# A change to a kernel

A Trainium2 kernel in raw Bass. Each change is traced through the code before it is run; then its result is given, and at the end why.

## The inputs

The reference program's inputs, by name, type and shape:

~~~text
x: float32 [64, 128, 128]
adj: float32 [64, 128, 128]
L0_gnn_w_se: float32 [3, 128]
L0_gnn_b_se: float32 [3]
L0_gnn_conv1_w: float32 [128, 128, 1]
L0_gnn_bn1_g: float32 [128]
L0_gnn_bn1_b: float32 [128]
L0_gnn_bn1_m: float32 [128]
L0_gnn_bn1_v: float32 [128]
L0_gnn_conv2_w: float32 [128, 128, 17]
L0_gnn_bn2_g: float32 [128]
L0_gnn_bn2_b: float32 [128]
L0_gnn_bn2_m: float32 [128]
L0_gnn_bn2_v: float32 [128]
L0_gnn_w_msg: float32 [128, 128]
L0_gnn_b_msg: float32 [128]
L0_gnn_w_ih: float32 [384, 256]
L0_gnn_b_ih: float32 [384]
L0_gnn_w_hh: float32 [384, 128]
L0_gnn_b_hh: float32 [384]
L1_gnn_weight: float32 [128, 128]
L1_gnn_bias: float32 [128]
~~~

## The kernel

This version passes the check below. Lines that stand in the diff are not repeated here, as marked.

~~~python
import concourse.bass as bass
from concourse import mybir
from contextlib import ExitStack
F32 = mybir.dt.float32
F32R = mybir.dt.float32r
ALU = mybir.AluOpType
ACT = mybir.ActivationFunctionType
B, N, D = 64, 128, 128
GG = 4
W = GG * N
NG = B // GG
TAPS = 17
PAD = TAPS // 2
EPS = 1e-5
SE = 9
# ... lines 16 to 22 stand in the diff
        def sb(name, shape, dt=F32):
            return ctx.enter_context(nc.sbuf_tensor(name, shape, dt))
        def pb(name):
            return ctx.enter_context(nc.psum_tensor(name, [128, 512], F32))
        def sem(name):
            return ctx.enter_context(nc.semaphore(name))
        x_all = sb("x_all", [128, B * D])
        adj_all = sb("adj_all", [128, B * N])
        vec = sb("vec", [128, NV])
# ... lines 32 to 41 stand in the diff
        w_msg = early[:, 2 * D:3 * D]
        w_l1 = late[:, 0:D]
        msg_bias = late[:, D:D + W]
        l1_bias = late[:, D + W:D + 2 * W]
        neg_half = sb("neg_half", [128, GG])
        bn_var = sb("bn_var", [128, 2])
        bn_rs = sb("bn_rs", [128, 2])
# ... lines 49 to 54 stand in the diff
        st1 = sb("st1", [128, GG, 6])
        mv1 = sb("mv1", [128, GG, 2])
        ve1 = sb("ve1", [128, GG])
        rs1 = sb("rs1", [128, GG])
        hn = sb("hn", [128, W])
        hT = [sb(f"hT{i}", [128, W]) for i in range(2)]
# ... lines 61 to 69 stand in the diff
        right = sb("right", [SE, W])
        expd = sb("expd", [128, W])
        attT = sb("attT", [128, W])
        msg_t = sb("msg_t", [128, W])
# ... lines 74 to 90 stand in the diff
        st2 = sb("st2", [128, GG, 6])
        mv2 = sb("mv2", [128, GG, 2])
        ve2 = sb("ve2", [128, GG])
        rs2 = sb("rs2", [128, GG])
        hn2 = sb("hn2", [128, W])
        h2 = sb("h2", [128, W])
        uT = sb("uT", [128, W])
# ... lines 98 to 104 stand in the diff
        vec_loaded, early_loaded, conv_loaded, gate_loaded, late_loaded = map(
            sem, ("vec_loaded", "early_loaded", "conv_loaded", "gate_loaded", "late_loaded"))
        stored = sem("stored")
        waits_carried = [sem(f"waits_carried_{e}") for e in ("dve", "pool")]
# ... lines 109 to 128 stand in the diff
        def have(eng, s, n):
            if not isinstance(n, int) or n > 0:
                eng.wait_ge(s, n)
        def carry(eng):
            eng.sem_inc(waits_carried[eng is nc.gpsimd], 1)
        def steps(eng, step, first=-2):
            for t in range(first, 2):
                step(t, t // 2, t % 2)
            with eng.Fori(1, NG // 2 - 1) as u:
                step(2 * u, u, 0)
                step(2 * u + 1, u, 1)
            for t in range(NG - 2, NG + 1):
                step(t, t // 2, t % 2)
        def live(t, k=0):
            return not isinstance(t, int) or 0 <= t + k < NG
        def cols(g):
            return bass.ds(g * W, W)
        def graph(g, j):
            return bass.ds(g * W + j * N, N)
        def loaded(eng, pair, u, par, k):
            eng.wait_ge(pair[(par + k) % 2], 16 * (u + (par + k) // 2 + 1))
        block = ctx.enter_context(nc.Block())
        @block.sync
        def _(sp):
# ... lines 153 to 160 stand in the diff
                loaded(sp, adj_loaded, u, par, 2)
                sp.dma_start(x_all[:, cols(t + 4)], x_in[:, cols(t + 4)]).then_inc(x_loaded[par], 16)
                sp.dma_start(adj_all[:, cols(t + 4)], adj_in[:, cols(t + 4)]).then_inc(adj_loaded[par], 16)
            def step(t, u, par):
                if live(t, 4) and not (isinstance(t, int) and t + 4 < 2):
                    load(t, u, par)
                if live(t, -1):
                    sp.wait_ge(out_set, t)
# ... lines 169 to 174 stand in the diff
            for t in range(NG - 4, NG + 1):
                step(t, t // 2, t % 2)
            sp.wait_ge(stored, 16 * NG)
        @block.tensor
        def _(pe):
            def split_product(acc, w_hi, w_lo, m_hi, m_lo, start, stop):
# ... lines 181 to 191 stand in the diff
                return split_product(acc[:], gate_hi[:, w], gate_lo[:, w], m_hi[:], m_lo[:], start, stop)
# ... lines 193 to 198 stand in the diff
                    have(pe, hn_set, a + 1)
                    have(pe, nlo_set, a)
                    for j in range(GG):
                        last = pe.transpose(pF[:, j * N:(j + 1) * N], hn[:, j * N:(j + 1) * N], ident[:])
# ... lines 203 to 225 stand in the diff
                        have(pe, c1_set, a + 1)
                    for j in range(GG):
                        last = pe.transpose(pH[:, j * N:(j + 1) * N], oT[:, j * N:(j + 1) * N], ident[:])
                    last.then_inc(o_placed, 1)
                if live(t, 1):
                    have(pe, sy_set, a + 1)
                    for j in range(GG):
                        last = pe.matmul(pF[:, j * N:(j + 1) * N], hT[other][:, j * N:(j + 1) * N], w_msg,
# ... lines 234 to 240 stand in the diff
                    for j in range(GG):
                        last = pe.matmul(pF[:, j * N:(j + 1) * N], left[:, j * N:(j + 1) * N],
                                         right[:, j * N:(j + 1) * N], start=True, stop=True)
                    last.then_inc(dist_done, 1)
                if live(t):
                    if isinstance(t, int) and t == 0:
                        pe.wait_ge(gate_split, 1)
                    have(pe, v_set, g)
                    have(pe, tz_set, g)
                    gate_part(pN, 2, 2, h_hi[par], h_lo[par], True, True)
                    gate_part(pR, 2, 0, h_hi[par], h_lo[par], True, False)
                    gate_part(pZ, 2, 1, h_hi[par], h_lo[par], True, False)
                    have(pe, nlo_set, g + 1)
                    gate_part(pR, 1, 0, n_hi[par], n_lo[par], False, False)
                    gate_part(pZ, 1, 1, n_hi[par], n_lo[par], False, False)
                    gate_part(pI, 1, 2, n_hi[par], n_lo[par], True, False)
                if live(t, -1):
                    have(pe, h2_set, d + 1)
                    for j in range(GG):
                        last = pe.matmul(pH[:, j * N:(j + 1) * N], h2[:, j * N:(j + 1) * N],
                                         adj_all[:, graph(d, j)], start=True, stop=True)
                    last.then_inc(uT_done, 1)
                if live(t):
                    have(pe, xclo_set, g + 1)
                    gate_part(pR, 0, 0, xc_hi, xc_lo, False, True)
                    gate_part(pZ, 0, 1, xc_hi, xc_lo, False, True)
                    gate_part(pI, 0, 2, xc_hi, xc_lo, False, True).then_inc(gates_done, 1)
                if live(t, 1):
                    have(pe, att_set, a + 1)
                    have(pe, msg_set, a + 1)
                    for j in range(GG):
                        last = pe.matmul(pF[:, j * N:(j + 1) * N], msg[:, j * N:(j + 1) * N],
                                         attT[:, j * N:(j + 1) * N], start=True, stop=True)
                    last.then_inc(nmp_done, 1)
                if live(t, -1):
                    have(pe, uT_set, d + 1)
                    if isinstance(t, int) and t == 1:
                        pe.wait_ge(late_loaded, 16)
                    for j in range(GG):
                        last = pe.matmul(pH[:, j * N:(j + 1) * N], uT[:, j * N:(j + 1) * N], w_l1,
                                         start=True, stop=True)
                    last.then_inc(l1_done, 1)
            steps(pe, step)
        @block.scalar
        def _(act):
            act.dma_start(vec[:], vec_in).then_inc(vec_loaded, 16)
            act.dma_start(adj_all[:, 0:W], adj_in[:, 0:W]).then_inc(adj_loaded[0], 16)
            act.dma_start(adj_all[:, W:2 * W], adj_in[:, W:2 * W]).then_inc(adj_loaded[1], 16)
            act.dma_start(late[:], late_in).then_inc(late_loaded, 16)
            act.wait_ge(vecs_set, 1)
# ... lines 291 to 318 stand in the diff
                    act.activation(h2[:], hn2[:], ACT.Relu).then_inc(h2_set, 1)
                if live(t, 1):
                    have(act, dist_done, a + 1)
                    have(act, att_set, a)
                    act.activation(expd[:], pF[:], ACT.Exp, scale=-1.0).then_inc(exp_set, 1)
                if live(t, -1):
# ... lines 325 to 333 stand in the diff
            dve.memset(neg_half[:], -0.5).then_inc(half_set, 1)
            dve.wait_ge(vec_loaded, 16)
            dve.tensor_scalar(bn_var[:, 0:1], vec[:, V_V1:V_V1 + 1], EPS, None, ALU.add)
            dve.tensor_scalar(bn_var[:, 1:2], vec[:, V_V2:V_V2 + 1], EPS, None, ALU.add).then_inc(var_set, 1)
            dve.tensor_tensor(rz_s[:], vec[:, V_IR:V_IZ + 1], vec[:, V_HR:V_HZ + 1], ALU.add).then_inc(rzs_set, 1)
            dve.wait_ge(bnrs_set, 1)
            dve.tensor_tensor(bn_a[:, 0:1], bn_rs[:, 0:1], vec[:, V_G1:V_G1 + 1], ALU.mult)
            dve.tensor_tensor(bn_a[:, 1:2], bn_rs[:, 1:2], vec[:, V_G2:V_G2 + 1], ALU.mult).then_inc(bna_set, 1)
            dve.wait_ge(bna_set, 1)
            dve.tensor_tensor(bn_t[:, 0:1], bn_a[:, 0:1], vec[:, V_M1:V_M1 + 1], ALU.mult)
            dve.tensor_tensor(bn_t[:, 1:2], bn_a[:, 1:2], vec[:, V_M2:V_M2 + 1], ALU.mult).then_inc(bnt_set, 1)
            dve.wait_ge(bnt_set, 1)
            dve.tensor_tensor(bn_b[:, 0:1], vec[:, V_B1:V_B1 + 1], bn_t[:, 0:1], ALU.subtract)
# ... lines 347 to 360 stand in the diff
                loaded(dve, x_loaded, u, par, 2)
                for j in range(GG):
                    last = dve.bn_stats(st1[:, j, :], x_all[:, graph(b, j)])
                last.then_inc(st1_set, 1)
                have(dve, st1_set, b + 1)
                carry(dve)
                for j in range(GG):
                    last = dve.bn_aggr(mv1[:, j, :], st1[:, j, :])
                last.then_inc(mv1_set, 1)
                have(dve, mv1_set, b + 1)
                dve.tensor_scalar(ve1[:], mv1[:, :, 1], EPS, None, ALU.add).then_inc(ve1_set, 1)
            def apply1(t):
                b = t + 2
                have(dve, rs1_set, b + 1)
                have(dve, hT_placed, b)
                for j in range(GG):
                    last = dve.tensor_scalar(hn[:, j * N:(j + 1) * N], x_all[:, graph(b, j)], mv1[:, j, 0:1],
                                             rs1[:, j:j + 1], ALU.subtract, ALU.mult)
                last.then_inc(hn_set, 1)
# ... lines 380 to 395 stand in the diff
                    apply1(t)
# ... lines 397 to 415 stand in the diff
                    last.then_inc(st2_set, 1)
                    have(dve, st2_set, d + 1)
                    carry(dve)
                    for j in range(GG):
                        last = dve.bn_aggr(mv2[:, j, :], st2[:, j, :])
                    last.then_inc(mv2_set, 1)
                    have(dve, mv2_set, d + 1)
                    dve.tensor_scalar(ve2[:], mv2[:, :, 1], EPS, None, ALU.add).then_inc(ve2_set, 1)
                if live(t, 1):
                    if isinstance(t, int) and t == -1:
                        dve.wait_ge(late_loaded, 16)
                    have(dve, msg_done, a + 1)
                    have(dve, msg_set, a)
                    dve.tensor_tensor(msg_t[:], pF[:], msg_bias, ALU.add).then_inc(msgt_set, 1)
                if live(t, -1):
                    have(dve, rs2_set, d + 1)
                    have(dve, h2_set, d)
                    for j in range(GG):
                        last = dve.tensor_scalar(hn2[:, j * N:(j + 1) * N], x1[:, j * N:(j + 1) * N],
# ... lines 435 to 443 stand in the diff
                    dve.tensor_scalar(xc_hi[:], ct[:], 0.0, None, ALU.max).then_inc(xchi_set, 1)
                    have(dve, xchi_set, g + 1)
                    dve.scalar_tensor_tensor(xc_lo[:], ct[:], 0.0, xc_hi[:].bitcast(F32), ALU.max, ALU.subtract)\
                       .then_inc(xclo_set, 1)
                if live(t, 1):
                    loaded(dve, adj_loaded, u, par, 1)
                    have(dve, exp_set, a + 1)
                    have(dve, nmp_done, a)
                    dve.tensor_tensor(attT[:], expd[:], adj_all[:, cols(a)], ALU.mult).then_inc(att_set, 1)
# ... lines 453 to 467 stand in the diff
            pool.memset(ident[:], 0.0).then_inc(ident_zero, 1)
            pool.wait_ge(ident_zero, 1)
            pool.affine_select(out=ident[:], in_=ident[:], compare_op=ALU.not_equal, fill=1.0, base=0,
                               pattern=[[-1, 128]], channel_multiplier=1).then_inc(ident_set, 1)
            pool.wait_ge(half_set, 1)
            pool.wait_ge(var_set, 1)
# ... lines 474 to 522 stand in the diff
                    pool.tensor_tensor(x1b[:], x1[:], l1_bias, ALU.add).then_inc(x1b_set, 1)
            steps(pool, step)
def kernel(**inputs):
    import numpy as np
    import concourse.bacc as bacc
    from concourse.bass_utils import run_bass_kernel_spmd
    p = {k: np.asarray(v) for k, v in inputs.items()}
    f = {k.removeprefix("L0_gnn_"): v for k, v in p.items()}
    one, zero = np.ones(3, np.float32), np.zeros(3, np.float32)
    gap = np.zeros(SE2 - SE, np.float32)
    tail = np.zeros(128 - SE2 - SE, np.float32)
    b_se, w_se = f["b_se"], f["w_se"].T
    zw = np.zeros((D, 3), np.float32)
    se_x = np.concatenate([b_se, b_se, one, gap, b_se, one, b_se, tail])
    se_t = np.concatenate([one, b_se, one, gap, -2 * one, one, b_se, tail])
    se_a = np.concatenate([zero, one, zero, gap, zero, zero, one, tail])
    w_s = np.concatenate([w_se, w_se, zw, np.zeros((D, SE2 - SE), np.float32), w_se, zw, w_se,
                          np.zeros((D, 128 - SE2 - SE), np.float32)], axis=1)
    vec = np.stack([f["bn1_g"], f["bn1_b"], f["bn1_m"], f["bn1_v"], f["bn2_g"], f["bn2_b"], f["bn2_m"], f["bn2_v"],
                    *f["b_ih"].reshape(3, D), *f["b_hh"].reshape(3, D), se_x, se_t, se_a], axis=1)
    rows = lambda b: np.broadcast_to(np.tile(b, GG), (128, W))
    arrays = {
        "x_in": p["x"].transpose(1, 0, 2).reshape(N, B * D),
# ... lines 546 to 552 stand in the diff
    arrays = {k: np.ascontiguousarray(a) for k, a in arrays.items()}
    nc = bacc.Bacc("TRN2", target_bir_lowering=False, num_devices=1)
    args = [nc.dram_tensor(k, a.shape, F32, kind="ExternalInput").ap() for k, a in arrays.items()]
    out = nc.dram_tensor("out", (N, B * D), F32, kind="ExternalOutput").ap()
    gnn_kernel(nc, *args, out)
    r = run_bass_kernel_spmd(nc, [arrays], core_ids=[0])
    return r.results[0]["out"].reshape(N, B, D).transpose(1, 0, 2)
~~~

## The check

Each version is built for the chip and then run in the instruction-level simulator with its race detector on. The run must end, and the outputs must be finite and agree with the reference within bounds. A version can fail by a data race, a semaphore race, a deadlock, NaN or inf, wrong values, a read of memory that it has not written, or a refusal by the build. The simulator fills memory that was never written with NaN and refuses most reads of bytes that still belong to an earlier tile. The race detector takes semaphore waits and drains, with what follows from them, as order. Queue order serves between TensorE's matmuls and transposes, except in the row-tile case below; on another engine it does not order a compute instruction's write after an earlier compute instruction's read, whatever the distance. It also counts as data races, when nothing orders them, two engines on one PSUM bank and 32-partition quadrant, reads included; two matmuls from different row tiles of one tiling mode into one bank and quadrant; and two Pool instructions in which different Q7 cores both read or both write the same 16 partitions, the cores being counted from each operand's start partition. A wait on an engine's compute instruction covers its earlier compute instructions. Most reads of SBUF or PSUM bytes last written under another tensor's name are refused, padding included.

## Change 1, to the kernel above

~~~diff
--- before.py
+++ after.py
@@ -16,7 +16,11 @@
 SE2 = 32
 V_G1, V_B1, V_M1, V_V1, V_G2, V_B2, V_M2, V_V2, V_IR, V_IZ, V_IN, V_HR, V_HZ, V_HN, V_SX, V_ST, V_SA = range(17)
 NV = 17
-CHUNKS = ((0, 5), (5, 9), (9, 13), (13, 17))
+HALF = N // 2
+TE, TO = (TAPS + 1) // 2, TAPS // 2
+HA = HALF + 2
+PW = HALF + TE + 2
+PE0, PO0 = PAD // 2, PAD // 2 + 1
 def gnn_kernel(nc, x_in, adj_in, vec_in, early_in, conv_in, gate_in, late_in, out):
     ctx = ExitStack()
     with ctx:
@@ -32,10 +36,10 @@
         early = sb("early", [128, 3 * D])
         early_hi = sb("early_hi", [128, 2 * D], F32R)
         early_lo = sb("early_lo", [128, 2 * D], F32R)
-        conv = sb("conv", [128, TAPS * D])
-        conv_hi = sb("conv_hi", [128, TAPS * D], F32R)
-        conv_lo = sb("conv_lo", [128, TAPS * D], F32R)
-        gate = conv[:, 0:9 * D]
+        conv = x_all[:, B * D - (TAPS + TO) * D:]
+        conv_hi = sb("conv_hi", [128, (TAPS + TO) * D], F32R)
+        conv_lo = sb("conv_lo", [128, (TAPS + TO) * D], F32R)
+        gate = x_all[:, B * D - (TAPS + TO + 9) * D:B * D - (TAPS + TO) * D]
         gate_hi = sb("gate_hi", [128, 9 * D], F32R)
         gate_lo = sb("gate_lo", [128, 9 * D], F32R)
         late = sb("late", [128, D + 2 * W])
@@ -49,6 +53,7 @@
         bn_a = sb("bn_a", [128, 2])
         bn_t = sb("bn_t", [128, 2])
         bn_b = sb("bn_b", [128, 2])
+        neg_a2 = sb("neg_a2", [128, 1])
         rz_s = sb("rz_s", [128, 2])
         rz_b = sb("rz_b", [128, 2])
         hn_b = sb("hn_b", [128, 1])
@@ -61,9 +66,9 @@
         hTb = [sb(f"hTb{i}", [128, W]) for i in range(2)]
         h_hi = [sb(f"h_hi{i}", [128, W], F32R) for i in range(2)]
         h_lo = [sb(f"h_lo{i}", [128, W], F32R) for i in range(2)]
-        c1 = sb("c1", [128, GG, N])
-        c1_hi = [sb(f"c1_hi{i}", [128, GG, N + 2 * PAD], F32R) for i in range(2)]
-        c1_lo = [sb(f"c1_lo{i}", [128, GG, N + 2 * PAD], F32R) for i in range(2)]
+        c1 = sb("c1", [128, 3, GG, PW])
+        c1_hi = [sb(f"c1_hi{i}", [128, 3, GG, PW], F32R) for i in range(2)]
+        c1_lo = [sb(f"c1_lo{i}", [128, 3, GG, PW], F32R) for i in range(2)]
         sx = sb("sx", [SE2 + SE, W])
         sy = sb("sy", [SE2 + SE, W])
         left = sb("left", [SE, W])
@@ -74,17 +79,21 @@
         msg = sb("msg", [128, W])
         n_hi = [sb(f"n_hi{i}", [128, W], F32R) for i in range(2)]
         n_lo = [sb(f"n_lo{i}", [128, W], F32R) for i in range(2)]
+        A2 = sb("A2", [128, GG, HA])
+        base_e = sb("base_e", [128, GG, HALF])
+        base_o = sb("base_o", [128, GG, HALF])
+        odd = sb("odd", [128, GG, HALF])
         ct = sb("ct", [128, W])
         xc_hi = sb("xc_hi", [128, W], F32R)
         xc_lo = sb("xc_lo", [128, W], F32R)
         tr = sb("tr", [128, W])
         tz = sb("tz", [128, W])
         ghn = sb("ghn", [128, W])
-        u = sb("u", [128, W])
+        rh = sb("rh", [128, W])
         v = sb("v", [128, W])
         nn = sb("nn", [128, W])
-        dif = sb("dif", [128, W])
-        zw = sb("zw", [128, W])
+        zh = sb("zh", [128, W])
+        zn = sb("zn", [128, W])
         oT = sb("oT", [128, W])
         x1 = sb("x1", [128, W])
         x1b = sb("x1b", [128, W])
@@ -98,7 +107,7 @@
         ident = sb("ident", [128, 128])
         pF = pb("pF")
         pH = pb("pH")
-        pC = pb("pC")
+        pA, pBC = pb("pA"), pb("pBC")
         pR, pZ, pI, pN = pb("pR"), pb("pZ"), pb("pI"), pb("pN")
         x_loaded = [sem(f"x_loaded{i}") for i in range(2)]
         adj_loaded = [sem(f"adj_loaded{i}") for i in range(2)]
@@ -109,20 +118,22 @@
         half_set, var_set, bnrs_set, bna_set, bnt_set, bnb_set, rzs_set, vecs_set = map(
             sem, ("half_set", "var_set", "bnrs_set", "bna_set", "bnt_set", "bnb_set", "rzs_set", "vecs_set"))
         ident_zero, ident_set, pads_set = map(sem, ("ident_zero", "ident_set", "pads_set"))
-        early_rounded, early_split, conv_rounded, conv_split, gate_rounded, gate_split = map(
-            sem, ("early_rounded", "early_split", "conv_rounded", "conv_split", "gate_rounded", "gate_split"))
+        early_rounded, early_split, conv_rounded, conv_split, sum_set, gate_rounded, gate_split = map(
+            sem, ("early_rounded", "early_split", "conv_rounded", "conv_split", "sum_set", "gate_rounded", "gate_split"))
         st1_set, mv1_set, ve1_set, rs1_set, hn_set = map(sem, ("st1_set", "mv1_set", "ve1_set", "rs1_set", "hn_set"))
         hT_placed, hT_set, hhi_set, hlo_set, hTb_set = map(
             sem, ("hT_placed", "hT_set", "hhi_set", "hlo_set", "hTb_set"))
-        conv1_done, c1_set, c1hi_set, c1lo_set = map(sem, ("conv1_done", "c1_set", "c1hi_set", "c1lo_set"))
+        conv1_done, c1_set, c1sum_set, c1hi_set, c1lo_set = map(
+            sem, ("conv1_done", "c1_set", "c1sum_set", "c1hi_set", "c1lo_set"))
         s_done, sy_set, lr_set = map(sem, ("s_done", "sy_set", "lr_set"))
         dist_done, exp_set, att_set = map(sem, ("dist_done", "exp_set", "att_set"))
         msg_done, msgt_set, msg_set = map(sem, ("msg_done", "msgt_set", "msg_set"))
         nmp_done, nhi_set, nlo_set = map(sem, ("nmp_done", "nhi_set", "nlo_set"))
-        conv2_done, ct_set, xchi_set, xclo_set = map(sem, ("conv2_done", "ct_set", "xchi_set", "xclo_set"))
+        convA_done, A2_set, base_set, conv2_done, odd_set, ct_set, xchi_set, xclo_set = map(
+            sem, ("convA_done", "A2_set", "base_set", "conv2_done", "odd_set", "ct_set", "xchi_set", "xclo_set"))
         gates_done = sem("gates_done")
-        ghn_set, tz_set, u_set, v_set, nn_set, dif_set, zw_set, oT_set = map(
-            sem, ("ghn_set", "tz_set", "u_set", "v_set", "nn_set", "dif_set", "zw_set", "oT_set"))
+        ghn_set, tz_set, u_set, v_set, nn_set, zh_set, zn_set, oT_set = map(
+            sem, ("ghn_set", "tz_set", "u_set", "v_set", "nn_set", "zh_set", "zn_set", "oT_set"))
         o_placed, x1_set, st2_set, mv2_set, ve2_set, rs2_set, hn2_set, h2_set, x1b_set = map(
             sem, ("o_placed", "x1_set", "st2_set", "mv2_set", "ve2_set", "rs2_set", "hn2_set", "h2_set", "x1b_set"))
         uT_done, uT_set, l1_done, out_set = map(sem, ("uT_done", "uT_set", "l1_done", "out_set"))
@@ -153,8 +164,7 @@
             sp.dma_start(x_all[:, 0:W], x_in[:, 0:W]).then_inc(x_loaded[0], 16)
             sp.dma_start(early[:], early_in).then_inc(early_loaded, 16)
             sp.dma_start(x_all[:, W:2 * W], x_in[:, W:2 * W]).then_inc(x_loaded[1], 16)
-            sp.dma_start(conv[:], conv_in).then_inc(conv_loaded, 16)
-            sp.wait_ge(conv_split, 1)
+            sp.dma_start(conv[:, 0:TAPS * D], conv_in).then_inc(conv_loaded, 16)
             sp.dma_start(gate, gate_in).then_inc(gate_loaded, 16)
             def load(t, u, par):
                 loaded(sp, x_loaded, u, par, 2)
@@ -169,6 +179,7 @@
                     sp.dma_start(out[:, cols(t - 1)], x_all[:, cols(t - 1)]).then_inc(stored, 16)
             for t in range(-2, 2):
                 step(t, t // 2, t % 2)
+            sp.wait_ge(gate_split, 1)
             with sp.Fori(1, NG // 2 - 2) as u:
                 step(2 * u, u, 0)
                 step(2 * u + 1, u, 1)
@@ -181,11 +192,16 @@
                 pe.matmul(acc, w_hi, m_hi, start=start, stop=False)
                 pe.matmul(acc, w_hi, m_lo, start=False, stop=False)
                 return pe.matmul(acc, w_lo, m_hi, start=False, stop=stop)
-            def conv2_taps(par, lo, hi):
+            def conv2_taps(par, product, lo, hi):
+                taps = TO if product == 1 else TE
+                acc = (pA[:, 0:GG * HA], pBC[:, 0:W // 2], pBC[:, W // 2:W])[product]
+                start, width = ((0, HA), (1, HALF), (1, HALF))[product]
                 for k in range(lo, hi):
-                    last = split_product(pC[:], conv_hi[:, k * D:(k + 1) * D], conv_lo[:, k * D:(k + 1) * D],
-                                         c1_hi[par][:, :, k:k + N], c1_lo[par][:, :, k:k + N],
-                                         start=k == 0, stop=k == TAPS - 1)
+                    w = k if product == 0 or k == TO and product == 2 else (TE + k if product == 1 else TAPS + k)
+                    last = split_product(acc, conv_hi[:, w * D:(w + 1) * D], conv_lo[:, w * D:(w + 1) * D],
+                                         c1_hi[par][:, product, :, start + k:start + k + width],
+                                         c1_lo[par][:, product, :, start + k:start + k + width],
+                                         start=k == 0, stop=k == taps - 1)
                 return last
             def gate_part(acc, part, which, m_hi, m_lo, start, stop):
                 w = slice((3 * part + which) * D, (3 * part + which + 1) * D)
@@ -193,6 +209,12 @@
             def step(t, u, par):
                 a, g, d = t + 1, t, t - 1
                 other = 1 - par
+                if live(t):
+                    if isinstance(t, int) and t == 0:
+                        pe.wait_ge(conv_split, 1)
+                    have(pe, c1lo_set, g + 1)
+                    have(pe, A2_set, g)
+                    conv2_taps(par, 0, 0, TE).then_inc(convA_done, 1)
                 if live(t, 1):
                     if isinstance(t, int) and t == -1:
                         pe.wait_ge(ident_set, 1)
@@ -203,23 +225,22 @@
                     last.then_inc(hT_placed, 1)
                 if live(t):
                     if isinstance(t, int) and t == 0:
-                        pe.wait_ge(conv_split, 1)
-                        pe.wait_ge(pads_set, 1)
-                    have(pe, c1lo_set, g + 1)
+                        pe.wait_ge(conv_split, 2)
                     have(pe, ct_set, g)
-                    conv2_taps(par, *CHUNKS[0])
-                    conv2_taps(par, *CHUNKS[1])
+                    conv2_taps(par, 1, 0, TO)
                 if live(t, 1):
                     if isinstance(t, int) and t == -1:
                         pe.wait_ge(early_split, 1)
                     have(pe, hlo_set, a + 1)
+                    split_product(pF[:], early_hi[:, D:2 * D], early_lo[:, D:2 * D], h_hi[other][:], h_lo[other][:],
+                                  True, True).then_inc(s_done, 1)
                     have(pe, out_set, a - 2)
                     split_product(pH[:], early_hi[:, 0:D], early_lo[:, 0:D], h_hi[other][:], h_lo[other][:],
                                   True, True).then_inc(conv1_done, 1)
-                    split_product(pF[:], early_hi[:, D:2 * D], early_lo[:, D:2 * D], h_hi[other][:], h_lo[other][:],
-                                  True, True).then_inc(s_done, 1)
-                if live(t):
-                    conv2_taps(par, *CHUNKS[2])
+                if live(t):
+                    if isinstance(t, int) and t == 0:
+                        pe.wait_ge(conv_split, 3)
+                    conv2_taps(par, 2, 0, 4)
                 if live(t, -1):
                     have(pe, oT_set, d + 1)
                     if live(t, 1):
@@ -234,7 +255,7 @@
                                          start=True, stop=True)
                     last.then_inc(msg_done, 1)
                 if live(t):
-                    conv2_taps(par, *CHUNKS[3]).then_inc(conv2_done, 1)
+                    conv2_taps(par, 2, 4, TE).then_inc(conv2_done, 1)
                 if live(t, 1):
                     have(pe, lr_set, a + 1)
                     have(pe, msgt_set, a + 1)
@@ -291,28 +312,33 @@
             def step(t, u, par):
                 a, g, d = t + 1, t, t - 1
                 other = 1 - par
-                if live(t, -1):
-                    have(act, gates_done, d + 1)
-                    act.activation(tr[:], pR[:], ACT.Tanh, bias=rz_b[:, 0:1], scale=0.5)
-                    act.activation(ghn[:], pN[:], ACT.Identity, bias=hn_b[:, 0:1], scale=0.5).then_inc(ghn_set, 1)
-                    have(act, oT_set, d)
-                    act.activation(tz[:], pZ[:], ACT.Tanh, bias=rz_b[:, 1:2], scale=0.5).then_inc(tz_set, 1)
-                    have(act, v_set, d + 1)
-                    act.activation(nn[:], v[:], ACT.Tanh, bias=vec[:, V_IN:V_IN + 1], scale=1.0).then_inc(nn_set, 1)
+                if live(t):
+                    have(act, convA_done, g + 1)
+                    have(act, base_set, g)
+                    act.activation(A2[:].rearrange("p g m -> p (g m)"), pA[:, 0:GG * HA], ACT.Identity, bias=0.0,
+                                   scale=bn_a[:, 1:2]).then_inc(A2_set, 1)
                 if live(t, 1):
                     have(act, hT_placed, a + 1)
-                    have(act, dif_set, a - 1)
+                    have(act, zh_set, a - 1)
                     act.activation(hT[other][:], pF[:], ACT.Relu).then_inc(hT_set, 1)
-                    have(act, conv1_done, a + 1)
-                    have(act, c1lo_set, a)
-                    act.activation(c1[:].rearrange("p g n -> p (g n)"), pH[:], ACT.Relu, bias=bn_b[:, 0:1],
-                                   scale=bn_a[:, 0:1]).then_inc(c1_set, 1)
                     have(act, s_done, a + 1)
                     have(act, lr_set, a)
                     act.activation(sx[:], pF[0:SE2 + SE, :], ACT.Identity, bias=vec[0:SE2 + SE, V_SX:V_SX + 1],
                                    scale=1.0)
                     act.activation(sy[:], pF[0:SE2 + SE, :], ACT.Identity, bias=vec[0:SE2 + SE, V_ST:V_ST + 1],
                                    scale=vec[0:SE2 + SE, V_SA:V_SA + 1]).then_inc(sy_set, 1)
+                    if isinstance(t, int) and t == -1:
+                        act.wait_ge(pads_set, 1)
+                    have(act, conv1_done, a + 1)
+                    have(act, c1lo_set, a)
+                    nodes = pH[:].rearrange("p (g m two) -> p g m two", g=GG, two=2)
+                    act.activation(c1[:, 0, :, PE0:PE0 + HALF], nodes[:, :, :, 0], ACT.Relu, bias=bn_b[:, 0:1],
+                                   scale=bn_a[:, 0:1])
+                    act.activation(c1[:, 1, :, PO0:PO0 + HALF], nodes[:, :, :, 1], ACT.Relu, bias=bn_b[:, 0:1],
+                                   scale=bn_a[:, 0:1]).then_inc(c1_set, 1)
+                    have(act, msgt_set, a + 1)
+                    have(act, nmp_done, a)
+                    act.activation(msg[:], msg_t[:], ACT.Relu).then_inc(msg_set, 1)
                 if live(t, -1):
                     have(act, hn2_set, d + 1)
                     have(act, uT_done, d)
@@ -325,9 +351,18 @@
                     have(act, uT_done, d + 1)
                     have(act, l1_done, d)
                     act.activation(uT[:], pH[:], ACT.Copy).then_inc(uT_set, 1)
+                if live(t):
+                    have(act, gates_done, g + 1)
+                    act.activation(tr[:], pR[:], ACT.Tanh, bias=rz_b[:, 0:1], scale=0.5)
+                    act.activation(ghn[:], pN[:], ACT.Identity, bias=hn_b[:, 0:1], scale=0.5).then_inc(ghn_set, 1)
+                    have(act, oT_set, g)
+                    act.activation(tz[:], pZ[:], ACT.Tanh, bias=rz_b[:, 1:2], scale=0.5).then_inc(tz_set, 1)
                 if live(t, 1):
                     have(act, nmp_done, a + 1)
                     act.activation(n_hi[other][:], pF[:], ACT.Copy).then_inc(nhi_set, 1)
+                if live(t):
+                    have(act, v_set, g + 1)
+                    act.activation(nn[:], v[:], ACT.Tanh, bias=vec[:, V_IN:V_IN + 1], scale=1.0).then_inc(nn_set, 1)
             steps(act, step)
         @block.vector
         def _(dve):
@@ -347,14 +382,12 @@
             dve.tensor_tensor(bn_b[:, 1:2], vec[:, V_B2:V_B2 + 1], bn_t[:, 1:2], ALU.subtract)
             dve.wait_ge(rzs_set, 1)
             dve.tensor_scalar(rz_b[:], rz_s[:], 0.5, None, ALU.mult)
+            dve.tensor_scalar(neg_a2[:], bn_a[:, 1:2], -1.0, None, ALU.mult)
             dve.tensor_scalar(hn_b[:], vec[:, V_HN:V_HN + 1], 0.5, None, ALU.mult).then_inc(vecs_set, 1)
-            for buf in (*c1_hi, *c1_lo):
-                dve.memset(buf[:, :, 0:PAD].bitcast(F32), 0.0)
-                last = dve.memset(buf[:, :, PAD + N:2 * PAD + N].bitcast(F32), 0.0)
-            last.then_inc(pads_set, 1)
-            def split(whole, hi, lo, rounded, done):
+            dve.memset(c1[:], 0.0).then_inc(pads_set, 1)
+            def split(whole, hi, lo, rounded, done, n=1):
                 dve.tensor_copy(hi, whole).then_inc(rounded, 1)
-                dve.wait_ge(rounded, 1)
+                dve.wait_ge(rounded, n)
                 dve.tensor_tensor(lo, whole, hi.bitcast(F32), ALU.subtract).then_inc(done, 1)
             def normalise1(t, u, par):
                 b = t + 2
@@ -380,16 +413,6 @@
             def step(t, u, par):
                 a, g, d = t + 1, t, t - 1
                 other = 1 - par
-                if live(t, -1):
-                    have(dve, ghn_set, d + 1)
-                    dve.scalar_tensor_tensor(u_[:], tr[:], 1.0, ghn[:], ALU.add, ALU.mult).then_inc(u_set, 1)
-                    have(dve, u_set, d + 1)
-                    dve.tensor_tensor(v[:], pI[:], u_[:], ALU.add).then_inc(v_set, 1)
-                    have(dve, dif_set, d + 1)
-                    dve.scalar_tensor_tensor(zw[:], tz[:], 1.0, dif[:], ALU.add, ALU.mult).then_inc(zw_set, 1)
-                    have(dve, zw_set, d + 1)
-                    have(dve, o_placed, d)
-                    dve.scalar_tensor_tensor(oT[:], zw[:], 0.5, nn[:], ALU.mult, ALU.add).then_inc(oT_set, 1)
                 if live(t, 2):
                     normalise1(t, u, par)
                 if isinstance(t, int) and t == -2:
@@ -397,19 +420,32 @@
                     dve.wait_ge(early_loaded, 16)
                     split(early[:, 0:2 * D], early_hi[:], early_lo[:], early_rounded, early_split)
                 if live(t, 1):
+                    have(dve, hT_set, a + 1)
+                    dve.tensor_copy(h_hi[other][:], hT[other][:]).then_inc(hhi_set, 1)
+                    have(dve, hhi_set, a + 1)
+                    dve.tensor_tensor(h_lo[other][:], hT[other][:], h_hi[other][:].bitcast(F32), ALU.subtract)\
+                       .then_inc(hlo_set, 1)
+                if live(t, 2) and not (isinstance(t, int) and t == -2):
+                    apply1(t)
+                if live(t, 1):
                     have(dve, sy_set, a + 1)
                     have(dve, dist_done, a)
                     dve.tensor_tensor(left[:], sx[0:SE, :], sy[0:SE, :], ALU.mult)
                     dve.tensor_tensor(right[:], sx[SE2:SE2 + SE, :], sy[SE2:SE2 + SE, :], ALU.mult).then_inc(lr_set, 1)
-                if live(t, 2) and not (isinstance(t, int) and t == -2):
-                    apply1(t)
                 if isinstance(t, int) and t == -1:
                     dve.wait_ge(conv_loaded, 16)
-                    split(conv[:], conv_hi[:], conv_lo[:], conv_rounded, conv_split)
+                    for n, (lo, hi) in enumerate(((0, TE), (TE, TAPS), (TAPS, TAPS + TO))):
+                        if n == 2:
+                            dve.tensor_tensor(conv[:, lo * D:hi * D], conv[:, 0:TO * D], conv[:, TE * D:TAPS * D],
+                                              ALU.add).then_inc(sum_set, 1)
+                            dve.wait_ge(sum_set, 1)
+                        c = slice(lo * D, hi * D)
+                        split(conv[:, c], conv_hi[:, c], conv_lo[:, c], conv_rounded, conv_split, n + 1)
                 if live(t, -1):
                     have(dve, o_placed, d + 1)
                     have(dve, x1b_set, d)
-                    dve.tensor_tensor(x1[:], pH[:], x_all[:, cols(d)], ALU.add).then_inc(x1_set, 1)
+                    dve.scalar_tensor_tensor(x1[:], pH[:], 0.5, x_all[:, cols(d)], ALU.mult, ALU.add)\
+                       .then_inc(x1_set, 1)
                     have(dve, x1_set, d + 1)
                     for j in range(GG):
                         last = dve.bn_stats(st2[:, j, :], x1[:, j * N:(j + 1) * N])
@@ -435,9 +471,16 @@
                                                  mv2[:, j, 0:1], rs2[:, j:j + 1], ALU.subtract, ALU.mult)
                     last.then_inc(hn2_set, 1)
                 if live(t):
+                    phase = ct[:].rearrange("p (g m two) -> p g m two", g=GG, two=2)
+                    pB = pBC[:, 0:W // 2].rearrange("p (g m) -> p g m", g=GG)
+                    pC = pBC[:, W // 2:W].rearrange("p (g m) -> p g m", g=GG)
                     have(dve, conv2_done, g + 1)
-                    have(dve, hTb_set, g + 1)
-                    dve.scalar_tensor_tensor(ct[:], pC[:], bn_a[:, 1:2], hTb[par][:], ALU.mult, ALU.add)\
+                    have(dve, base_set, g + 1)
+                    dve.scalar_tensor_tensor(odd[:], pC, bn_a[:, 1:2], base_o[:], ALU.mult, ALU.add)\
+                       .then_inc(odd_set, 1)
+                    dve.scalar_tensor_tensor(phase[:, :, :, 0], pB, bn_a[:, 1:2], base_e[:], ALU.mult, ALU.add)
+                    have(dve, odd_set, g + 1)
+                    dve.scalar_tensor_tensor(phase[:, :, :, 1], pB, neg_a2[:], odd[:], ALU.mult, ALU.add)\
                        .then_inc(ct_set, 1)
                     have(dve, ct_set, g + 1)
                     have(dve, gates_done, g)
@@ -453,15 +496,27 @@
                 if isinstance(t, int) and t == -1:
                     dve.wait_ge(gate_loaded, 16)
                     split(gate, gate_hi[:], gate_lo[:], gate_rounded, gate_split)
+                if live(t):
+                    have(dve, ghn_set, g + 1)
+                    dve.scalar_tensor_tensor(rh[:], tr[:], 1.0, ghn[:], ALU.add, ALU.mult).then_inc(u_set, 1)
+                    have(dve, u_set, g + 1)
+                    dve.tensor_tensor(v[:], pI[:], rh[:], ALU.add).then_inc(v_set, 1)
+                    have(dve, tz_set, g + 1)
+                    dve.scalar_tensor_tensor(zh[:], tz[:], 1.0, hT[par][:], ALU.add, ALU.mult).then_inc(zh_set, 1)
                 if live(t, 1):
                     have(dve, nhi_set, a + 1)
                     dve.tensor_tensor(n_lo[other][:], pF[:], n_hi[other][:].bitcast(F32), ALU.subtract)\
                        .then_inc(nlo_set, 1)
+                if live(t):
+                    have(dve, nn_set, g + 1)
+                    dve.scalar_tensor_tensor(zn[:], tz[:], 1.0, nn[:], ALU.subtract, ALU.mult).then_inc(zn_set, 1)
+                    have(dve, zn_set, g + 1)
+                    have(dve, o_placed, g)
+                    dve.tensor_tensor(oT[:], zh[:], zn[:], ALU.subtract).then_inc(oT_set, 1)
                 if live(t, -1):
                     have(dve, l1_done, d + 1)
                     have(dve, x1b_set, d + 1)
                     dve.tensor_tensor(x_all[:, cols(d)], pH[:], x1b[:], ALU.add).then_inc(out_set, 1)
-            u_ = u
             steps(dve, step)
         @block.gpsimd
         def _(pool):
@@ -474,49 +529,40 @@
             pool.tensor_tensor(bn_rs[:], bn_var[:], neg_half[:, 0:2], ALU.pow).then_inc(bnrs_set, 1)
             pool.wait_ge(vecs_set, 1)
             def step(t, u, par):
-                a, d = t + 1, t - 1
+                a, g, d = t + 1, t, t - 1
                 other = 1 - par
-                if live(t, -1):
-                    have(pool, nn_set, d + 1)
-                    have(pool, zw_set, d)
-                    pool.tensor_tensor(dif[:], hT[other][:], nn[:], ALU.subtract).then_inc(dif_set, 1)
                 if live(t, 2) and isinstance(t, int) and t == -2:
                     have(pool, ve1_set, t + 3)
                     pool.tensor_tensor(rs1[:], ve1[:], neg_half[:], ALU.pow).then_inc(rs1_set, 1)
-                if live(t, 1):
-                    have(pool, hT_set, a + 1)
-                    carry(pool)
-                    pool.tensor_scalar(h_hi[other][:], hT[other][:], 1.0, 0.0, ALU.mult, ALU.add).then_inc(hhi_set, 1)
-                    have(pool, hhi_set, a + 1)
-                    pool.tensor_tensor(h_lo[other][:], hT[other][:], h_hi[other][:].bitcast(F32), ALU.subtract)\
-                        .then_inc(hlo_set, 1)
+                if live(t):
+                    have(pool, A2_set, g + 1)
+                    have(pool, ct_set, g)
+                    phase = hTb[par][:].rearrange("p (g m two) -> p g m two", g=GG, two=2)
+                    pool.tensor_tensor(base_e[:], phase[:, :, :, 0], A2[:, :, 0:HALF], ALU.add)
+                    pool.tensor_tensor(base_o[:], phase[:, :, :, 1], A2[:, :, 1:HALF + 1], ALU.subtract)\
+                        .then_inc(base_set, 1)
                 if live(t, 2) and not (isinstance(t, int) and t == -2):
                     have(pool, ve1_set, t + 3)
                     have(pool, hn_set, t + 2)
                     pool.tensor_tensor(rs1[:], ve1[:], neg_half[:], ALU.pow).then_inc(rs1_set, 1)
                 if live(t, 1):
-                    have(pool, c1_set, a + 1)
-                    have(pool, conv2_done, a - 1)
-                    carry(pool)
-                    pool.tensor_scalar(c1_hi[other][:, :, PAD:PAD + N], c1[:], 1.0, 0.0, ALU.mult, ALU.add)\
-                        .then_inc(c1hi_set, 1)
-                    have(pool, c1hi_set, a + 1)
-                    pool.tensor_tensor(c1_lo[other][:, :, PAD:PAD + N], c1[:],
-                                       c1_hi[other][:, :, PAD:PAD + N].bitcast(F32), ALU.subtract)\
-                        .then_inc(c1lo_set, 1)
-                    have(pool, ct_set, a - 1)
+                    have(pool, hT_set, a + 1)
                     carry(pool)
                     pool.tensor_scalar(hTb[other][:], hT[other][:], bn_b[:, 1:2], 1.0, ALU.add, ALU.mult)\
                         .then_inc(hTb_set, 1)
+                    have(pool, c1_set, a + 1)
+                    pool.tensor_tensor(c1[:, 2, :, PE0:PO0 + HALF], c1[:, 0, :, PE0:PO0 + HALF],
+                                       c1[:, 1, :, PE0:PO0 + HALF], ALU.add).then_inc(c1sum_set, 1)
+                    have(pool, conv2_done, a - 1)
+                    have(pool, c1sum_set, a + 1)
+                    carry(pool)
+                    pool.tensor_scalar(c1_hi[other][:], c1[:], 1.0, 0.0, ALU.mult, ALU.add).then_inc(c1hi_set, 1)
+                    have(pool, c1hi_set, a + 1)
+                    pool.tensor_tensor(c1_lo[other][:], c1[:], c1_hi[other][:].bitcast(F32), ALU.subtract)\
+                        .then_inc(c1lo_set, 1)
                 if live(t, -1):
                     have(pool, ve2_set, d + 1)
                     pool.tensor_tensor(rs2[:], ve2[:], neg_half[:], ALU.pow).then_inc(rs2_set, 1)
-                if live(t, 1):
-                    have(pool, msgt_set, a + 1)
-                    have(pool, nmp_done, a)
-                    carry(pool)
-                    pool.tensor_scalar(msg[:], msg_t[:], 0.0, 0.0, ALU.max, ALU.add).then_inc(msg_set, 1)
-                if live(t, -1):
                     if isinstance(t, int) and t == 1:
                         pool.wait_ge(late_loaded, 16)
                     have(pool, out_set, d)
@@ -546,7 +592,8 @@
         "adj_in": p["adj"].transpose(2, 0, 1).reshape(N, B * N),
         "vec_in": vec,
         "early_in": np.concatenate([f["conv1_w"][:, :, 0].T, w_s, f["w_msg"].T], axis=1),
-        "conv_in": f["conv2_w"].transpose(1, 2, 0).reshape(D, TAPS * D),
+        "conv_in": np.concatenate([f["conv2_w"][:, :, 0::2], f["conv2_w"][:, :, 1::2]], axis=2)
+        .transpose(1, 2, 0).reshape(D, TAPS * D),
         "gate_in": np.concatenate([f["w_ih"][:, 0:D].T, f["w_ih"][:, D:2 * D].T, f["w_hh"].T], axis=1),
         "late_in": np.concatenate([p["L1_gnn_weight"], rows(f["b_msg"]), rows(p["L1_gnn_bias"])], axis=1),
     }
~~~

### Trace

1. Hunks in order.
 - Constants: `HALF`=64, `TE`=9, `TO`=8, `HA`=66, `PW`=75, `PE0`=4, `PO0`=5 replace `CHUNKS`.
 - `conv` and `gate` become tail columns of `x_all`; `conv_hi/lo` grow to 25·D.
 - New `neg_a2`, `A2`, `base_e`, `base_o`, `odd`; `c1`, `c1_hi`, `c1_lo` become [128,3,4,75]; `rh`, `zh`, `zn` replace `u`, `dif`, `zw`.
 - PSUM: `pC` becomes `pA` and `pBC`, eight banks in all. New semaphores to match.
 - SP: no `conv_split` wait; `gate_split` wait before the loop.
 - PE: conv2 becomes three half-rate products; `s` goes before conv1.
 - ACT: `A2`, phased `c1`, `msg` added; the tanh work moves to the end of the group's own step.
 - DVE: gains `h_hi/h_lo`; the GRU tail (`rh`, `v`, `zh`, `zn`, `oT`) moves from the start of step t+1 to the end of step t, ahead of `out_set`. `x1` scales by 0.5.
 - Pool: loses `dif`, `h_hi/h_lo` and `msg`; gains `base` and `c1[:,2]`. Host: `conv_in` reordered.

2. Space. Large buffers in bytes per partition: x and adj 65536, vec 68, early with its halves 3584, conv halves 25600, gate halves 9216, late 4608, hn/hT/hTb/h_hi/h_lo 18432, five c1 buffers 18000, sx/sy/left/right 8192, expd/attT/msg_t/msg 8192, n halves 8192, A2/base/odd 4128, fourteen W-wide from `ct` to `x1b` 28672, hn2/h2/uT 6144, ident 512. The sum is 209076; small vectors add about 400, and some hundreds more if padded. The Trainium skill's SBUF page gives about 208 KiB usable, 212992 bytes, so it fits.

3. Does a load overwrite `conv` or `gate`? Gate is graphs 30..38, conv 39..63. SP's static steps load up to group 5 (graphs 20..23). `sp.wait_ge(gate_split, 1)` precedes the rest, and DVE's gate split follows its conv split, so one wait covers both. Both are the tensor `x_all`, so no foreign name is read. `gate_split` comes in DVE step -1, which needs only loads already issued; no cycle.

4. Is the arithmetic right? e[m] sits at m+4 and o[m] at m+5. Product 0 reads index m+k, which is e[m+k-4]; product 1 reads 1+k+m, o[m+k-4]. `c1[:,2]` over 4..68 holds o[j]+e[j+1] at j+5. So C = y_odd + B(m) + A(m+1), and y_even = A(m)+B(m). `base_o` subtracts `A2[:, :, 1:HALF+1]`, and B is subtracted by `neg_a2`. The ninth tap of product 2 uses w=8, the even tap alone. The highest index read is 8+65=73, under 75. Values agree. The GRU gives (1+z)h-(z-1)n, halved in `x1`: right.

5. `pBC` holds two groups in one bank. Product 1 ends before product 2 starts with `start=k == 0`. That clears the bits over the bank but not the data, and B gets no further matmul, so B survives. Reuse is guarded by `have(pe, ct_set, g)`, and `pA` by `A2_set`.

6. c1 hazards. The zero fill reaches ACT through `act.wait_ge(pads_set, 1)`. ACT rewrites `c1` after `c1lo_set` a. Pool's `c1_hi[other]` write waits for `conv2_done` a-1, the last reader of that parity. The sum waits on `c1_set`, whose writer waited for Pool's previous reads. Closed.

7. hT reuse: is Pool's `hTb` read of group a-2 done before ACT overwrites `hT[other]`? ACT earlier waited for `convA_done` g+1, and PE before that for `c1lo_set` g+1, which Pool increments after that read. `zh_set` a-1 covers DVE. `tz`, `nn` and `zn` are held by `oT_set` g and `o_placed`. `hTb[other]` is overwritten after own-queue waits such as `c1hi_set` that cover the base reads.

8. Deadlock? One steady step: ACT `msg` waits `msgt_set`, which needs `msg_done`, after PE's o transposes, which need `c1_set`, already issued by ACT. DVE's `x1` needs only those transposes. Pool's `rs1` needs `A2_set` from the head of ACT's step. No cycle shows.

9. pH. Its last reader in a DVE step is `dve.tensor_tensor(x_all[:, cols(d)], pH[:], x1b[:], ALU.add).then_inc(out_set, 1)`. The next writer in a middle step, say t=8, is conv1 under `have(pe, out_set, a - 2)` = 7, which covers group 6's output from DVE step 7. Fine there.

10. At t=15, a=16, `live(t, 1)` is false, so conv1 and its `out_set` wait are absent. The first pH writer on PE is then `pe.transpose(pH..., oT...)`, guarded only by `have(pe, oT_set, d + 1)` = 15. Formerly the fifteenth `oT` was issued in DVE step 15, after step 14's output add, so that wait covered the add. Now it is issued in DVE step 14, before the add for group 13 in the same step. `oT_set` ≥ 15 can thus hold while that add has not read pH.

11. Does another PE wait close it? In step 15 before the transposes: `c1lo_set` 16 traces to conv1 of step 14, which waited only `out_set` 13 (up to group 12). `A2_set` 15 and `ct_set` 15 come from step 14 before the add. `conv_split` waits are for t=0 only. The add itself needs `l1_done` 14 and `x1b_set` 14, and PE runs on after l1. Nothing needs `out_set` 14. At t=16 it repeats: `oT_set` 16 precedes the add for group 14.

12. In time the matmuls of step 15 may leave the add room, but between PE and DVE the detector counts only semaphore order. PE writes while DVE may read the same pH bytes and bank, which the skill's PSUM page names as a collision.

13. The remaining places close, so the forecast is an unordered access to `pH` in the last steps, from `oT` moving ahead of `out_set` where conv1's wait no longer runs. It holds on every schedule, since it is a missing edge; nothing earlier is found to fail.

Verdict before the run: it fails with a data race (chance of passing: 7 in 100).

### Result

The version failed with a data race.

~~~text
PsumBankConflict: PSUM bank conflict (core 0): PE WRITE(pH) and the earlier DVE READ(pH) both use PSUM bank 1, partitions 0-31, and nothing orders them: the earlier instruction is DVE instruction #705 and engine PE is only synchronized with DVE instructions through #704.
Prior Instruction I-1945 : DVE TensorTensor wait:S[x1b_set]>=14 out=[dt.float32@x_all_set+6656:[[8192, 128], [1, 512]]] in=[dt.float32@pH_set:[[512, 128], [1, 512]], dt.float32@x1b_set:[[512, 128], [1, 512]]] op=AluOpType.add  update:S[out_set]++1
Current Instruction I-1091 :  PE Matmult wait:S[oT_set]>=15 out=[dt.float32@pH_set:[[512, 128], [1, 128]]] in=[dt.float32@ident_set:[[128, 128], [1, 128]], dt.float32@oT_set:[[512, 128], [1, 128]]] start_tensor_calc=True stop_tensor_calc=True is_transpose=True tile_size=(128, 128) tile_position=(0, 0) 
~~~

## Trying a fix

Step 10 found it: DVE #705, writing `x_all` at 6656 = 13·512, is group 13's add; the PE transpose waits only `oT_set` ≥ 15. A repair can supply `out_set` ≥ 14 there, and 15 at t=16; `have(pe, out_set, d)` before the transposes supplies both.

~~~diff
--- before.py
+++ after.py
@@ -244,4 +244,5 @@
                 if live(t, -1):
                     have(pe, oT_set, d + 1)
+                    have(pe, out_set, d)
                     if live(t, 1):
                         have(pe, c1_set, a + 1)
~~~

Each `o` transpose now follows the add of group d-1, the last reader of `pH`. In middle steps d equals a-2, which conv1 already waits for, so nothing tightens there. At t=15 and 16 the add needs `l1_done` and `x1b_set` of the preceding step, so no cycle forms. All `out_set` increments come from DVE in order. The gate banks and GRU buffers of the last two steps recount as ordered; values there remain the smaller risk. Chance of passing: 90 in 100.

The patched version passed the check.

The run confirms that the added wait orders both pH reuses, at t=15 and t=16; the patched version was not run on a chip. It cures the fault. In middle steps conv1 already holds the same order, so the added wait brings new order only in the last two steps. The try's "the last reader of `pH`" is false in middle steps: there ACT reads conv1's result in between, which `have(pe, c1_set, a + 1)` covers.

## Why change 1 failed

Before the change, DVE queued the fifteenth `oT` at the start of its step 15, behind the output add of step 14. A wait on an engine's compute instruction covers its earlier compute instructions, so the transposes' one wait covered the add too.

The deciding rule, from the race detector's message and the Trainium skill's PSUM page, is that two engines on one bank and quadrant must be ordered by semaphores. On a chip such an overlap raises `PSUM_COLLISION` and can spoil the data read. Whether the two accesses would overlap in time on a chip was not tested.

The trace in hindsight. Steps 10 and 11 decided it, with the right pair, step and wait values.

Step 8 is false in "DVE's `x1` needs only those transposes": the code also has `have(dve, x1b_set, d)`, which Pool meets in the previous step, so no cycle follows.

Recounting confirms 209076 bytes in step 2, graphs 30..38 and 39..63 in step 3, and `out_set` 13 for step 14's conv1 in step 11.

Step 11's "Nothing needs `out_set` 14" holds only for what PE has waited on by then: Pool's `have(pool, out_set, d)` at t=15 and SP's `sp.wait_ge(out_set, t)` at t=14 both wait for 14, but PE waits on nothing that follows them before that transpose. The place that step 11 names at t=16 was not reached in the failing version; the patched version covers it with `out_set` 15. The pass also settles, for this check, the doubts on space, values and deadlock in steps 2, 4 and 8.

To carry over. When a change moves a producer ahead of another instruction on its engine, recheck every wait on that producer's semaphore that silently covered the other instruction. Do so especially in the last pipeline steps, where a `live` guard removes the explicit wait.
